# A change to a kernel

A Trainium2 kernel in raw Bass. Each change is traced through the code before it is run; then its result is given, and at the end why.

## The inputs

From the reference program:

~~~python
kernel_name = 'mk_xattn_ffn_d2_seqx_r8_c143a3'
~~~

The reference program's inputs, by name, type and shape:

~~~text
x: float32 [2, 256, 128]
ctx_1024: float32 [2, 512, 128]
mask_BxS2_bf1: bool [2, 512]
L0_xattn_Wq: float32 [128, 128]
L0_xattn_Wk: float32 [128, 128]
L0_xattn_Wv: float32 [128, 128]
L0_xattn_Wo: float32 [128, 128]
L0_xattn_bo: float32 [128]
L0_ffn_W_router: float32 [128, 8]
L0_ffn_b_router: float32 [8]
L0_ffn_W1: float32 [8, 128, 512]
L0_ffn_b1: float32 [8, 512]
L0_ffn_W2: float32 [8, 512, 128]
L0_ffn_b2: float32 [8, 128]
L1_xattn_cos: float32 [512, 32]
L1_xattn_sin: float32 [512, 32]
L1_xattn_ln_lat_g: float32 [128]
L1_xattn_ln_lat_b: float32 [128]
L1_xattn_ln_ctx_g: float32 [128]
L1_xattn_ln_ctx_b: float32 [128]
L1_xattn_Wq: float32 [128, 1024]
L1_xattn_Wkv: float32 [128, 2048]
L1_xattn_Wo: float32 [1024, 128]
L1_xattn_bo: float32 [128]
L1_ffn_weight: float32 [128, 128]
L1_ffn_bias: float32 [128]
~~~

## The kernel

This version passes the check below. Parts that the changes do not touch are left out, as marked.

~~~python
import math
from contextlib import ExitStack
import numpy as np
import concourse.bass as bass
from concourse import mybir
P = 128
B, S, S2, D = 2, 256, 512, 128
T, C = B * S, B * S2
TT, CT = T // P, C // P
QT, KT = S // P, S2 // P
H = 16
DK0 = D // H
DK1 = 64
HALF = DK1 // 2
PAIRS = H // 2
G = H // 4
E, FF, FT = 8, 4 * D, 4
NPART = 3
ROWS = NPART * NPART * DK0
MASK_ROW = ROWS
MAX_ROW = 96
NEG = 1.0e10
EPS = 1e-5
CLIP = 11.0
RING = 8
RING1 = 6
UNITS = B * H
ONE_ONE = float(np.uint32(0x3F803F80).view(np.float32))
MAGIC = 1.5 * 2.0 ** 23
def build(nc, a, out):
    f32, f32r, bf16, u8 = mybir.dt.float32, mybir.dt.float32r, mybir.dt.bfloat16, mybir.dt.uint8
    ALU, ACT, AX = mybir.AluOpType, mybir.ActivationFunctionType, mybir.AxisListType
    ctx = ExitStack()
    with ctx:
        def sb(name, shape, dt=f32):
            return ctx.enter_context(nc.sbuf_tensor(name, shape, dt))
        def over(name, shape, dt, offset):
            return nc.alloc_sbuf_tensor_at(name, shape, dt, offset=offset)
        def next_at():
            return (nc.sbuf_base + 31) // 32 * 32
        def sem(name):
            return ctx.enter_context(nc.semaphore(name))
        k_scr = nc.dram_tensor("k_scr", (B, NPART, P, S2), bf16, kind="Internal").ap()
        q_scr = nc.dram_tensor("q_scr", (B, NPART, P, S), bf16, kind="Internal").ap()
        m_scr = nc.dram_tensor("m_scr", (NPART, C), bf16, kind="Internal").ap()
        reg_k_at = next_at()
        reg_k = sb("reg_k", [P, 8192])
        Ks = reg_k[:, :].bitcast(bf16).rearrange("p (b h t) -> p b h t", b=B, h=H)
        kst0 = over("kst0", [P, H, S2], f32r, reg_k_at)
        reg_q = sb("reg_q", [P, 4096])
        Qs = reg_q[:, :].bitcast(bf16).rearrange("p (b h t) -> p b h t", b=B, h=H)
# ... lines 52 to 61 left out
        kf = reg_z[:, 0:1024]
# ... lines 63 to 81 left out
        ctx_tok = sb("ctx_tok", [P, CT, D])
# ... lines 83 to 87 left out
        yT = sb("yT", [P, T])
        l0w = sb("l0w", [P, 4, D])
# ... lines 90 to 97 left out
        maskb = sb("maskb", [P, C], u8)
        mask16 = sb("mask16", [16, C // 16], u8)
        mval = sb("mval", [16, 2, C // 16])
        mpart = sb("mpart", [16, NPART, C // 16], bf16)
        bias0, bias1, bias2 = (sb(n, [P, D]) for n in ("bias0", "bias1", "bias2"))
        lncol = sb("lncol", [P, 4])
        wr = sb("wr", [P, E])
        brow = sb("brow", [P, E])
        b1 = sb("b1", [P, E, FT])
        b2 = sb("b2", [E, D])
        wf = sb("wf", [P, D])
        ident = sb("ident", [P, P])
        identb = sb("identb", [P, P], bf16)
        ones = sb("ones", [P, P])
        tri = sb("tri", [P, E, E])
        mhalf = sb("mhalf", [P, 1])
        onesb = sb("onesb", [NPART, P], bf16)
        scr1 = sb("scr1", [P, 1])
        st = sb("st", [P, CT, 6])
        mv = sb("mv", [P, CT, 2])
        ve = sb("ve", [P, CT])
        rstd = sb("rstd", [P, CT])
        nmax = sb("nmax", [P, 2 * B, QT * H // 2])
        maxres = sb("maxres", [H, P])
        maxpart = sb("maxpart", [H, 2 * B, NPART, P], bf16)
        rs0 = sb("rs0", [P, TT, H])
        rs1 = sb("rs1", [P, 2, S])
        on0 = rs1[:, :, :].rearrange("p r (h d) -> p (r h) d", h=2 * H).rearrange("p (t h) d -> p t h d", t=TT)
# ... lines 126 to 136 left out
        st2 = [ctx.enter_context(nc.psum_tensor(f"st{i}", [P, 1024], f32)) for i in range(2)]
        b4, b5, b6, b7 = (ctx.enter_context(nc.psum_tensor(f"b{i}", [P, 512], f32)) for i in (4, 5, 6, 7))
        bank = [st2[0][:, 0:512], st2[0][:, 512:1024], st2[1][:, 0:512], st2[1][:, 512:1024],
                b4[:, :], b5[:, :], b6[:, :], b7[:, :]]
# ... lines 141 to 143 left out
        consts = sem("consts")
        pool_step = sem("pool_step")
        stats = sem("stats")
        pow_done = sem("pow_done")
        dve_step = sem("dve_step")
        normed = sem("normed")
        tr = sem("tr")
        k0_ps, q0_ps, v0_ps = sem("k0_ps"), sem("q0_ps"), sem("v0_ps")
        q0_f, v0_sb = sem("q0_f"), sem("v0_sb")
        parts = sem("parts")
        mparts = sem("mparts")
        scr_k, scr_q = sem("scr_k"), sem("scr_q")
        scr_m = sem("scr_m")
        stack = [sem(f"stack{b}") for b in range(B)]
        ctxn = sem("ctxn")
        v1_ps, v1_sb = sem("v1_ps"), sem("v1_sb")
        mx_ps, mx_done = sem("mx_ps"), sem("mx_done")
        misc_ps, misc_done = sem("misc_ps"), sem("misc_done")
        mt_parts = sem("mt_parts")
        max_rows = [sem(f"max_rows{q}") for q in range(2 * B)]
        st_ps, st_exp = sem("st_ps"), sem("st_exp")
        clipped, summed = sem("clipped"), sem("summed")
        pv0, o0_sb = sem("pv0"), sem("o0_sb")
        yT_sb = sem("yT_sb")
# ... lines 168 to 174 left out
        pv1, o1_sb = sem("pv1"), sem("o1_sb")
# ... lines 176 to 179 left out
        order = []
        maxima = [("mx", q, i) for q in range(2 * B) for i in range(H)]
        def next_maxima(n):
            for _ in range(min(n, len(maxima))):
                order.append(maxima.pop(0))
                if order[-1][2] == 1 and order[-1][1]:
                    order.append(("mt", order[-1][1] - 1))
            if order[-1][0] == "st" and ("mt", 2 * B - 1) not in order:
                order.append(("mt", 2 * B - 1))
# ... lines 189 to 223 left out
                order.append(("l1t", 0))
            if n >= B * E - 2:
                order.append(("q1", n - B * E + 2))
        for n in range(UNITS // 2):
            for e in range(2):
                order.append(("s1", 2 * n + e))
                if (n, e) in ((0, 0), (0, 1), (1, 0)):
                    order.append(("ln1", 1, 2 * n + e))
            if n + 2 < UNITS // 2:
                order.append(("q1", n + 2))
            if n:
                order.append(("o1", n - 1))
            if n < G:
                order.append(("ks", G + n))
            if n == 2:
                order.append(("l1t", 1))
            if n == PAIRS + 2:
                order.append(("w1o", 0))
        order += [("w1p", 1), ("o1", UNITS // 2 - 1), ("w1o", 1)]
        misc = {}
        norm = {}
        for item in order:
            if item[0] in ("mt", "t1", "t2", "wo", "yt", "rt", "wt", "b2", "kp", "l1t", "w1o"):
                misc[item] = len(misc) + 1
            if item[0] in ("wo", "w1o") or item[0] == "ln1" and item[2]:
                norm[item] = 3 + len(norm)
        def key_parts(i):
            if i < G:
                return rot[:, i, :, 1, :], rot[:, i, :, 0, :]
            i -= G
            return kround[:, 2 * (i % 2):2 * (i % 2) + 2, :], rk1[:, i // 2 * 2:i // 2 * 2 + 2, i % 2, :]
        def stacked(b, h):
            return kst0[:, h, :] if b == 0 else kst1[h // (H // 2)][:, h % (H // 2), :]
        def stacked_half(b, g, j, part, half):
            r = part * DK1 + half * HALF
            if b == 0:
                return kst0[r:r + HALF, 4 * g + j:4 * g + j + 5:4, :].bitcast(f32)
            return kst1[g // 2][r:r + HALF, j:j + 5:4, :].bitcast(f32)
        @block.sync
        def _(sp):
            def load(dst, src, s):
                sp.dma_start(dst, src).then_inc(s, 16)
            load(x[:, :, :], a["x"].rearrange("t p d -> p t d"), in_x)
            load(ctxT[:, :], a["ctxT"], in_ctxT)
            load(l0w[:, :, :], a["l0w"].rearrange("n p d -> p n d"), in_w0)
            load(ctx_tok[:, :, :], a["ctx"].rearrange("t p d -> p t d"), in_ctx)
            load(mask16[:, :], a["mask"].rearrange("a (p n) -> (a p) n", p=16), in_mask)
            load(maskb[:, :], a["mask"].broadcast_to([P, C]), in_mask)
            sp.wait_ge(mparts, 1)
            sp.dma_start(m_scr.rearrange("j (p n) -> p j n", p=16), mpart[:, :, :]).then_inc(scr_m, 16)
            for b in range(B):
                kp = kparts if b == 0 else kparts1
                qp = qparts if b == 0 else qparts1
                sp.wait_ge(consts, b + 2)
                sp.dma_start(Ks[MAX_ROW:MAX_ROW + NPART, b, :, :].rearrange("j h (k n) -> j (h k) n", n=P),
                             onesb[:, None, :].broadcast_to([NPART, H * KT, P])).then_inc(stack[b], 16)
                if b == 0:
                    sp.wait_ge(scr_m, 16)
                sp.dma_start(Ks[MASK_ROW:MASK_ROW + NPART, b, :, :],
                             m_scr[:, None, b * S2:(b + 1) * S2].broadcast_to([NPART, H, S2])).then_inc(stack[b], 16)
                sp.wait_ge(parts, 2 * b + 1)
                sp.dma_start(k_scr[b].rearrange("j p t -> p j t"), kp).then_inc(scr_k, 16)
                sp.wait_ge(parts, 2 * b + 2)
                sp.dma_start(q_scr[b].rearrange("j p t -> p j t"), qp).then_inc(scr_q, 16)
                sp.wait_ge(scr_k, 16 * (b + 1))
                for i in range(NPART):
                    r = i * NPART * DK0
                    sp.dma_start(Ks[r:r + NPART * DK0, b, :, :],
                                 k_scr[b].rearrange("j (d h) t -> (j d) h t", h=H)).then_inc(stack[b], 16)
                sp.wait_ge(scr_q, 16 * (b + 1))
                for i in range(NPART):
                    r = i * NPART * DK0
                    for j in range(NPART):
                        sp.dma_start(Qs[r + j * DK0:r + (j + 1) * DK0, b, :, :],
                                     q_scr[b, i].rearrange("(d h) t -> d h t", h=H)).then_inc(stack[b], 16)
            for q in range(4):
                load(cosT[32 * q:32 * q + 32, :], a["cosT"], in_rope)
                load(sinT[32 * q:32 * q + 32, :], a["sinT"], in_rope)
            load(wk1[:, :, :], a["wk1"].rearrange("p (n c) -> p n c", n=2 * G), in_wk)
            for q in range(2 * B):
                b, h0 = q // 2, 8 * (q % 2)
# ... lines 305 to 313 left out
            sp.dma_start(wq1, a["wq1"]).then_inc(in_wq, 16)
            sp.wait_ge(st_ps, UNITS)
            for i in range(G // 2):
                sp.wait_ge(kl_sb, 2 * i + 2)
# ... lines 318 to 338 left out
        def _(pool):
            steps = [0]
            def link(ins):
                steps[0] += 1
                ins.then_inc(pool_step, 1)
                pool.wait_ge(pool_step, steps[0])
            nc.gpsimd.memset(mhalf[:, :], -0.5)
            nc.gpsimd.memset(ones[:, :], 1.0)
# ... lines 347 to 350 left out
                                         base=0, pattern=[[-1, P]], channel_multiplier=1))
            link(nc.gpsimd.tensor_copy(identb[:, :], ident[:, :]))
            nc.gpsimd.affine_select(out=tri[:, :, :], in_=tri[:, :, :], compare_op=ALU.is_ge, fill=0.0,
                                    base=-1, pattern=[[1, E], [-1, E]], channel_multiplier=0).then_inc(consts, 1)
            pool.wait_ge(consts, 1)
            powers = [0]
            def power(tiles):
                powers[0] += 1
                pool.wait_ge(stats, powers[0])
                nc.gpsimd.tensor_tensor(rstd[:, 0:tiles], ve[:, 0:tiles], mhalf[:, :].broadcast_to([P, tiles]),
                                        ALU.pow).then_inc(pow_done, 1)
            power(TT)
            pool.wait_ge(in_mask, 32)
            link(nc.gpsimd.tensor_scalar(mval[:, 0, :], mask16[:, :], NEG, NEG, ALU.mult, ALU.subtract))
            link(nc.gpsimd.tensor_copy(mpart[:, 0, :], mval[:, 0, :]))
            link(nc.gpsimd.tensor_tensor(mval[:, 1, :], mval[:, 0, :], mpart[:, 0, :], ALU.subtract))
            link(nc.gpsimd.tensor_copy(mpart[:, 1, :], mval[:, 1, :]))
            nc.gpsimd.tensor_tensor(mpart[:, 2, :], mval[:, 1, :], mpart[:, 1, :], ALU.subtract).then_inc(mparts, 1)
            pool.wait_ge(mparts, 1)
            power(CT)
            pool.wait_ge(pow_done, 2)
            link(nc.gpsimd.memset(reg_q[64:128, 0:2048], ONE_ONE))
            nc.gpsimd.memset(reg_k[64:128, 0:4096], 0.0).then_inc(consts, 1)
            pool.wait_ge(consts, 2)
            link(nc.gpsimd.memset(v0[:, :, :, DK0:DK0 + 1], 1.0))
            link(nc.gpsimd.memset(reg_q[64:128, 2048:4096], ONE_ONE))
            nc.gpsimd.memset(reg_k[64:128, 4096:8192], 0.0).then_inc(consts, 1)
            pool.wait_ge(consts, 3)
            pool.wait_ge(in_small, 16 * 8)
            nc.gpsimd.tensor_tensor(xb[:, :, :], x[:, :, :], bias0[:, None, :].broadcast_to([P, TT, D]),
                                    ALU.add).then_inc(xbias, 1)
            for item in order:
# ... lines 383 to 385 left out
                elif kind == "ln1":
# ... lines 387 to 389 left out
                    if i != 1:
                        continue
                    pool.wait_ge(x_new, B + b + 1)
                    nc.gpsimd.tensor_tensor(xb[:, b * QT:(b + 1) * QT, :], x[:, b * QT:(b + 1) * QT, :],
                                            bias1[:, None, :].broadcast_to([P, QT, D]), ALU.add).then_inc(xbias, 1)
                elif kind == "kp":
                    n = item[1]
                    pool.wait_ge(rot_m, n + 1)
                    for half, op in ((0, ALU.subtract), (1, ALU.add)):
                        src = rot[:, n % G, half, :, :]
                        dst = src[:, 0, :] if n < G else rk1[:, n - G, half, :]
                        nc.gpsimd.tensor_tensor(dst, src[:, 0, :], src[:, 1, :], op).then_inc(rkey_sb, 1)
                elif kind == "s1":
                    u = item[1]
                    pool.wait_ge(clipped, u + 1)
                    if u:
                        pool.wait_ge(summed, u)
                    p4 = prob[:, u % RING1, :].rearrange("p (k q) -> p k q", k=KT)
                    link(nc.gpsimd.tensor_tensor(half_sums, p4[:, 0:2, :], p4[:, 2:4, :], ALU.add))
                    if u >= 4:
                        pool.wait_ge(pv1, (u - 4) // 2 + 1)
                    nc.gpsimd.tensor_tensor(sums[:, u % 4, :], half_sums[:, 0, :], half_sums[:, 1, :],
                                            ALU.add).then_inc(summed, 1)
                elif kind == "w1o":
                    b = item[1]
                    power(QT)
                    pool.wait_ge(x_new, 2 * B + b + 1)
                    nc.gpsimd.tensor_tensor(xb[:, b * QT:(b + 1) * QT, :], x[:, b * QT:(b + 1) * QT, :],
                                            bias2[:, None, :].broadcast_to([P, QT, D]), ALU.add).then_inc(xbias, 1)
        @block.scalar
        def _(act):
            def load(dst, src, s):
                act.dma_start(dst, src).then_inc(s, 16)
            load(wv1, a["wv1"], in_wv)
            load(lncol[:, :], a["lncol"], in_cols)
            for dst, name in ((bias0, "bias0"), (bias1, "bias1"), (bias2, "bias2"), (brow, "brow")):
                load(dst[:, :], a[name].broadcast_to([P, dst.shape[1]]), in_small)
            load(wr[:, :], a["wr"], in_small)
            load(b1[:, :, :], a["b1"], in_small)
            load(b2[:, :], a["b2"], in_small)
            load(wf[:, :], a["wf"], in_small)
            def values(n):
                act.wait_ge(v1_ps, n + 1)
                nc.scalar.activation(v1[:, n // 2, 512 * (n % 2):512 * (n % 2) + 512], bank[n % 4],
                                     ACT.Copy).then_inc(v1_sb, 1)
            act.wait_ge(q0_ps, 1)
            nc.scalar.activation(qf, bank[6], ACT.Copy, scale=1.0 / math.sqrt(DK0)).then_inc(q0_f, 1)
            for i in range(2):
                act.wait_ge(v0_ps, i + 1)
                nc.scalar.activation(v0[:, 4 * i:4 * i + 4, :, 0:DK0],
                                     bank[2 + i].rearrange("p (c h d) -> p c h d", c=4, h=H),
                                     ACT.Copy).then_inc(v0_sb, 1)
            act.wait_ge(in_cols, 16)
            for i in range(2):
                act.wait_ge(tr, 2 + i)
                nc.scalar.activation(ctxT[:, 512 * i:512 * i + 512], bank[i], ACT.Identity,
                                     scale=lncol[:, 2:3], bias=lncol[:, 3:4]).then_inc(ctxn, 1)
            for n in range(CT):
                values(n)
            for item in order:
# ... lines 450 to 452 left out
                elif kind == "st":
                    u = item[1]
                    act.wait_ge(st_ps, u + 1)
                    if u >= RING:
                        act.wait_ge(pv0, u // 4 - 1)
                    nc.scalar.activation(prob[:, u % RING, :], st2[u % 2][:, :], ACT.Exp).then_inc(st_exp, 1)
                elif kind == "rt":
                    b = item[1]
                    act.wait_ge(rt_lg, b + 1)
                    nc.scalar.activation(ex[:, b * QT:(b + 1) * QT, :], lg[:, b * QT:(b + 1) * QT, :],
                                         ACT.Exp).then_inc(rt_ex, 1)
                elif kind == "hid":
                    n = item[1]
                    for f in range(FT):
                        act.wait_ge(h_ps, n * FT + f + 1)
                        if n >= 2:
                            act.wait_ge(y_ps, n - 1)
                        nc.scalar.activation(hT[:, n % 2, f, :], bank[f][:, 0:S], ACT.Relu,
                                             bias=b1[:, n % E, f:f + 1]).then_inc(h_sb, 1)
                elif kind == "l1t":
                    b = item[1]
                    act.wait_ge(misc_ps, misc[item])
                    nc.scalar.activation(yT[:, b * S:(b + 1) * S], bank[7][:, 0:S], ACT.Identity,
                                         scale=lncol[:, 0:1], bias=lncol[:, 1:2]).then_inc(misc_done, 1)
                elif kind == "ks":
                    i = item[1]
                    act.wait_ge(rkey_sb, 2 * i + 2 if i < G else 2 * B * G)
                    if i >= G + 2:
                        act.wait_ge(kst_out[1][i % 2], 16 * 8)
                    rounded, rest = key_parts(i)
                    nc.scalar.activation(rounded.bitcast(f32r), rest, ACT.Copy).then_inc(kh_sb, 1)
                elif kind == "q1":
                    n = item[1]
                    act.wait_ge(q1_ps, n + 1)
                    if n >= 2:
                        act.wait_ge(st_ps, UNITS + 2 * n - 2)
                    nc.scalar.activation(qq[n % 2][:, 0, :], bank[6], ACT.Copy).then_inc(qh_sb, 1)
                elif kind == "s1":
                    u = item[1]
                    act.wait_ge(st_ps, UNITS + u + 1)
                    if u >= RING1:
                        act.wait_ge(pv1, (u - RING1) // 2 + 1)
                        act.wait_ge(summed, u - RING1 + 1)
                    elif u == 0:
                        act.wait_ge(rkey_sb, 2 * B * G)
                    nc.scalar.activation(prob[:, u % RING1, :], st2[u % 2][:, :], ACT.Exp,
                                         scale=DK1 ** -0.5).then_inc(st_exp, 1)
        @block.vector
        def _(dve):
            steps = [0]
            def link(ins):
                steps[0] += 1
                ins.then_inc(dve_step, 1)
                dve.wait_ge(dve_step, steps[0])
            norms = [0]
            def norm_stats(src, first, tiles):
                for t in range(tiles):
                    last = nc.vector.bn_stats(st[:, t, :], src[:, first + t, :])
                link(last)
                for t in range(tiles):
                    last = nc.vector.bn_aggr(mv[:, t, :], st[:, t, :])
                link(last)
                nc.vector.tensor_scalar_add(ve[:, 0:tiles], mv[:, 0:tiles, 1], EPS).then_inc(stats, 1)
            def norm_apply(dst, src, first, tiles):
                norms[0] += 1
                dve.wait_ge(pow_done, norms[0])
                for t in range(tiles):
                    last = nc.vector.tensor_scalar(dst[:, first + t, :], src[:, first + t, :], mv[:, t, 0:1],
                                                   rstd[:, t:t + 1], ALU.subtract, ALU.mult)
                last.then_inc(normed, 1)
            def layer_norm(dst, src, first, tiles):
                norm_stats(src, first, tiles)
                norm_apply(dst, src, first, tiles)
            def split(dst, src, tmp):
                link(nc.vector.tensor_copy(dst[0], src))
                link(nc.vector.tensor_tensor(tmp, src, dst[0], ALU.subtract))
                link(nc.vector.tensor_copy(dst[1], tmp))
                return nc.vector.tensor_tensor(dst[2], tmp, dst[1], ALU.subtract)
            def take(item):
                dve.wait_ge(misc_ps, misc[item])
            dve.wait_ge(in_x, 16)
            layer_norm(y, x, 0, TT)
            dve.wait_ge(in_ctx, 16)
            layer_norm(ctx_tok, ctx_tok, 0, CT)
            dve.wait_ge(tr, 1)
            nc.vector.tensor_copy(yT[:, :], bank[7]).then_inc(yT_sb, 1)
            dve.wait_ge(in_mask, 32)
            for b in range(B):
                dve.wait_ge(k0_ps, b + 1)
                last = nc.vector.tensor_tensor(kf[:, b * S2:(b + 1) * S2], bank[4 + b],
                                               maskb[:, b * S2:(b + 1) * S2], ALU.mult)
            link(last)
            for b in range(B):
                kp = kparts if b == 0 else kparts1
                qp = qparts if b == 0 else qparts1
                split([kp[:, j, :] for j in range(NPART)], kf[:, b * S2:(b + 1) * S2], res).then_inc(parts, 1)
                if b == 0:
                    dve.wait_ge(q0_f, 1)
                dve.wait_ge(parts, 2 * b + 1)
                split([qp[:, j, :] for j in range(NPART)], qf[:, b * S:(b + 1) * S], res2).then_inc(parts, 1)
                dve.wait_ge(parts, 2 * b + 2)
            nc.vector.memset(bank[6], 0.0).then_inc(o0_sb, 1)
            mx = 0
            for item in order:
# ... lines 557 to 563 left out
                elif kind == "mt":
# ... lines 565 to 568 left out
                    link(nc.vector.tensor_copy(dst[:, 0, :], src))
                    nc.vector.tensor_tensor(maxres[:, :], src, dst[:, 0, :], ALU.subtract).then_inc(misc_done, 1)
                    dve.wait_ge(misc_done, misc[item])
                    link(nc.vector.tensor_copy(dst[:, 1, :], maxres[:, :]))
                    nc.vector.tensor_tensor(dst[:, 2, :], maxres[:, :], dst[:, 1, :], ALU.subtract).then_inc(mt_parts, 1)
                elif kind == "pv" and item[2] == KT - 1:
                    g = item[1]
                    dve.wait_ge(pv0, g + 1)
                    if g == 0:
                        dve.wait_ge(stack[1], 16 * 14)
                    nc.vector.tensor_copy(o0[:, g, :], bank[6][:, 0:S]).then_inc(o0_sb, 1)
                elif kind == "t1":
# ... lines 581 to 584 left out
                    nc.vector.tensor_tensor(on0[:, t, :, :], o[:, :, 0:DK0],
                                            rs0[:, t, :, None].broadcast_to([P, H, DK0]), ALU.mult).then_inc(misc_done, 1)
                elif kind == "t2":
                    b = item[1]
                    take(item)
                    nc.vector.tensor_copy(oT0[:, b * S:(b + 1) * S], bank[7][:, 0:S]).then_inc(misc_done, 1)
                elif kind in ("wo", "w1o"):
# ... lines 592 to 608 left out
                    if kind == "w1o":
                        dve.wait_ge(normed, norm[item])
                        nc.vector.tensor_reduce(sc[:, 3 * b:3 * b + 1], y[:, b * QT:(b + 1) * QT, :], AX.XY, ALU.max,
                                                apply_absolute_value=True).then_inc(sc_sb, 1)
                elif kind == "yt":
                    b = item[1]
                    take(item)
                    nc.vector.tensor_copy(yT[:, b * S:(b + 1) * S], bank[7][:, 0:S]).then_inc(misc_done, 1)
                elif kind == "rt":
                    b = item[1]
# ... lines 619 to 689 left out
                elif kind == "ln1":
# ... lines 691 to 693 left out
                    if i == 1:
                        dve.wait_ge(normed, norm[item])
                    if i < 2:
                        norm_stats(y if i else x, b * QT, QT)
                elif kind == "s1":
                    u = item[1]
                    dve.wait_ge(st_exp, UNITS + u + 1)
                    nc.vector.tensor_scalar(prob[:, u % RING1, :], prob[:, u % RING1, :], math.exp(-CLIP),
                                            math.exp(CLIP), ALU.max, ALU.min).then_inc(clipped, 1)
                elif kind == "o1":
# ... lines 704 to 706 left out
                    nc.vector.tensor_tensor(oT1[:, n // PAIRS, n % PAIRS, :],
                                            bank[4 + n % 2][:, 0:S], rs1[:, n % 2, :], ALU.mult).then_inc(o1_sb, 1)
                    if n == 3:
                        nc.vector.tensor_reduce(sc[:, 1:2], wf[:, :], AX.X, ALU.add,
# ... lines 711 to 720 left out
            link(nc.vector.tensor_scalar(qz[:, :, :], y[:, :, :], sc[:, 6:7], MAGIC, ALU.mult, ALU.add))
            nc.vector.tensor_scalar(qzb[:, :, :], qz[:, :, :], MAGIC, -128.0, ALU.subtract, ALU.max).then_inc(qz_sb, 1)
            link(nc.vector.tensor_tensor(sc[:, 7:8], sc[:, 5:6], sc[:, 2:3], ALU.mult))
            dve.wait_ge(qz_ps, 1)
            nc.vector.tensor_scalar(qzT[:, :], bank[4].bitcast(bf16)[:, 0:T], 127.0, None, ALU.min).then_inc(qzT_sb, 1)
            dve.wait_ge(xbias, 1 + 2 * B)
            dve.wait_ge(f_ps, 1)
            nc.vector.scalar_tensor_tensor(out=qz[:, :, :], in0=bank[6].rearrange("p (t d) -> p t d", t=TT),
                                           scalar=sc[:, 7:8], in1=xb[:, :, :], op0=ALU.mult, op1=ALU.add).then_inc(fin, 1)
        @block.tensor
        def _(pe):
            def mm(o, l, r, start=True, stop=True):
                return nc.tensor.matmul(o, l, r, start=start, stop=stop)
            def transposes(src, first, tiles, dst):
                for t in range(tiles):
                    last = nc.tensor.transpose(dst[:, t * P:(t + 1) * P], src[:, first + t, :], ident[:, :])
                return last
            def values(n):
                if n >= 4:
                    pe.wait_ge(v1_sb, n - 3)
                mm(bank[n % 4], ctxT[:, (n // 2) * P:(n // 2 + 1) * P],
                   wv1[:, 512 * (n % 2):512 * (n % 2) + 512]).then_inc(v1_ps, 1)
            def free(item):
                if misc[item] > 1:
                    pe.wait_ge(misc_done, misc[item] - 1)
            pe.wait_ge(in_w0, 16)
            pe.wait_ge(in_ctxT, 16)
            for b in range(B):
                mm(bank[4 + b], l0w[:, 1, :], ctxT[:, b * S2:(b + 1) * S2]).then_inc(k0_ps, 1)
            pe.wait_ge(consts, 1)
            pe.wait_ge(normed, 1)
            transposes(y, 0, TT, bank[7]).then_inc(tr, 1)
            for i in range(2):
                for c in range(4):
                    ct = 4 * i + c
                    last = mm(bank[2 + i][:, c * D:(c + 1) * D], ctxT[:, ct * P:(ct + 1) * P], l0w[:, 2, :])
                last.then_inc(v0_ps, 1)
            pe.wait_ge(yT_sb, 1)
            mm(bank[6], l0w[:, 0, :], yT[:, :]).then_inc(q0_ps, 1)
            pe.wait_ge(normed, 2)
            for i in range(2):
                transposes(ctx_tok, 4 * i, 4, bank[i]).then_inc(tr, 1)
            pe.wait_ge(in_wv, 16)
            pe.wait_ge(v0_sb, 2)
            pe.wait_ge(ctxn, 2)
            for n in range(CT):
                values(n)
            mx = 0
            for item in order:
# ... lines 770 to 772 left out
                if kind == "v1":
                    values(item[1])
                elif kind == "mx":
                    _, q, i = item
                    b, h, t = q // 2, 8 * (q % 2) + i // 2, i % 2
                    if q % 2 == 0 and i == 0:
                        pe.wait_ge(stack[b], 16 * 14)
                    mx += 1
                    if mx > 2:
                        pe.wait_ge(mx_done, mx - 2)
                    mm(bank[4 + mx % 2], Qs[0:MAX_ROW, b, h, t * P:(t + 1) * P], Ks[0:MAX_ROW, b, h, :]).then_inc(mx_ps, 1)
                elif kind == "mt":
                    q = item[1]
# ... lines 786 to 788 left out
                elif kind == "st":
                    u = item[1]
                    b, h = u // H, u % H
                    if u % 8 == 0:
                        pe.wait_ge(max_rows[u // 8], 16 * NPART)
                    if u == 0:
                        pe.wait_ge(v1_sb, 2 * CT)
                    if u >= 2:
                        pe.wait_ge(st_exp, u - 1)
# ... lines 798 to 831 left out
                elif kind in ("yt", "l1t"):
                    b = item[1]
                    pe.wait_ge(normed, norm[("wo", b) if kind == "yt" else ("ln1", b, 2)])
                    transposes(y, b * QT, QT, bank[7]).then_inc(misc_ps, 1)
                elif kind == "rt":
                    b = item[1]
                    pe.wait_ge(in_small, 16 * 8)
                    for t in range(QT):
                        last = mm(bank[7][:, t * E:(t + 1) * E], yT[:, (b * QT + t) * P:(b * QT + t + 1) * P], wr[:, :])
# ... lines 841 to 905 left out
                elif kind == "s1":
# ... lines 907 to 915 left out
                    if u >= 2:
                        pe.wait_ge(st_exp, UNITS + u - 1)
                    for k in range(KT):
                        for part in range(2):
# ... lines 920 to 922 left out
                elif kind == "o1":
# ... lines 924 to 926 left out
                    if n >= 2:
                        pe.wait_ge(o1_sb, n - 1)
                    elif n == 0:
                        pe.wait_ge(y_acc, B * E)
# ... lines 931 to 937 left out
                    for e in range(2):
                        last = mm(dst[64 * e:64 * e + 64, S:2 * S], ones[:, 0:64], sums[:, (2 * n + e) % 4, :])
                    last.then_inc(pv1, 1)
                elif kind == "w1p":
                    pe.wait_ge(misc_done, misc[("w1o", 1)] - 1)
                    pe.wait_ge(ql_sb, UNITS // 2)
                    pe.wait_ge(o1_sb, UNITS // 2 - 1)
                    for t in range(QT):
                        for p in range(PAIRS - 1):
                            mm(bank[7 - t][:, 0:D], oT1[:, 1, p, t * P:(t + 1) * P], wo1[:, p, :],
                               start=(p == 0), stop=False)
                elif kind == "w1o":
                    b = item[1]
                    if b == 0:
                        pe.wait_ge(in_wo, 16)
                        pe.wait_ge(sc_sb, 1)
                        mm(bank[7][:, S:S + 1], ones[:, :], sc[:, 1:2])
                    pe.wait_ge(o1_sb, PAIRS * (b + 1))
                    for t in range(QT):
                        if b == 1:
# ... lines 958 to 963 left out
                    last.then_inc(misc_ps, 1)
            pe.wait_ge(misc_done, len(misc))
            for b in range(B):
                pe.wait_ge(sc_sb, 2 + b)
# ... lines 968 to 977 left out
def kernel(**inputs):
# ... lines 979 to 1002 left out
    aps = {n: nc.dram_tensor("in_" + n, a.shape, mybir.dt.from_np(a.dtype), kind="ExternalInput").ap()
           for n, a in arrays.items()}
    out = nc.dram_tensor("out_0", (TT, P, D), mybir.dt.float32, kind="ExternalOutput").ap()
# ... lines 1006 to 1009 left out
~~~

## The check

Each version is built for the chip and then run in the instruction-level simulator with its race detector on. The run must end, and the outputs must be finite and agree with the reference within bounds. A version can fail by a data race, a semaphore race, a deadlock, NaN or inf, wrong values, a read of memory that it has not written, or a refusal by the build. The simulator fills memory that was never written with NaN and refuses most reads of bytes that still belong to an earlier tile. The race detector takes semaphore waits and drains, with what follows from them, as order. Queue order serves between TensorE's matmuls and transposes, except in the row-tile case below; on another engine it does not order a compute instruction's write after an earlier compute instruction's read, whatever the distance. It also counts as data races, when nothing orders them, two engines on one PSUM bank and 32-partition quadrant, reads included; two matmuls from different row tiles of one tiling mode into one bank and quadrant; and two Pool instructions in which different Q7 cores both read or both write the same 16 partitions, the cores being counted from each operand's start partition. A wait on an engine's compute instruction covers its earlier compute instructions. Most reads of SBUF or PSUM bytes last written under another tensor's name are refused, padding included.

## Change 1, to the kernel above

~~~diff
--- before.py
+++ after.py
@@ -113,10 +113,11 @@
         mhalf = sb("mhalf", [P, 1])
         onesb = sb("onesb", [NPART, P], bf16)
         scr1 = sb("scr1", [P, 1])
-        st = sb("st", [P, CT, 6])
-        mv = sb("mv", [P, CT, 2])
-        ve = sb("ve", [P, CT])
-        rstd = sb("rstd", [P, CT])
+        st = sb("st", [P, CT + TT, 6])
+        mv = sb("mv", [P, CT + TT, 2])
+        ve = sb("ve", [P, CT + TT])
+        rstd = sb("rstd", [P, CT + TT])
+        shift = sb("shift", [P, CT])
         nmax = sb("nmax", [P, 2 * B, QT * H // 2])
         maxres = sb("maxres", [H, P])
         maxpart = sb("maxpart", [H, 2 * B, NPART, P], bf16)
@@ -155,6 +156,7 @@
         scr_k, scr_q = sem("scr_k"), sem("scr_q")
         scr_m = sem("scr_m")
         stack = [sem(f"stack{b}") for b in range(B)]
+        ctx_shift, ctx_normed = sem("ctx_shift"), sem("ctx_normed")
         ctxn = sem("ctxn")
         v1_ps, v1_sb = sem("v1_ps"), sem("v1_sb")
         mx_ps, mx_done = sem("mx_ps"), sem("mx_done")
@@ -227,10 +229,12 @@
         for n in range(UNITS // 2):
             for e in range(2):
                 order.append(("s1", 2 * n + e))
-                if (n, e) in ((0, 0), (0, 1), (1, 0)):
-                    order.append(("ln1", 1, 2 * n + e))
+                if n == 0 and e == 0:
+                    order.append(("ln1", 1, 0))
             if n + 2 < UNITS // 2:
                 order.append(("q1", n + 2))
+            if n < 2:
+                order.append(("ln1", 1, n + 1))
             if n:
                 order.append(("o1", n - 1))
             if n < G:
@@ -239,14 +243,14 @@
                 order.append(("l1t", 1))
             if n == PAIRS + 2:
                 order.append(("w1o", 0))
-        order += [("w1p", 1), ("o1", UNITS // 2 - 1), ("w1o", 1)]
+        order += [("w1p", 0, 3), ("o1", UNITS // 2 - 1), ("w1p", 3, PAIRS - 1), ("w1o", 1)]
         misc = {}
         norm = {}
         for item in order:
             if item[0] in ("mt", "t1", "t2", "wo", "yt", "rt", "wt", "b2", "kp", "l1t", "w1o"):
                 misc[item] = len(misc) + 1
             if item[0] in ("wo", "w1o") or item[0] == "ln1" and item[2]:
-                norm[item] = 3 + len(norm)
+                norm[item] = 2 + len(norm)
         def key_parts(i):
             if i < G:
                 return rot[:, i, :, 1, :], rot[:, i, :, 0, :]
@@ -264,38 +268,46 @@
             def load(dst, src, s):
                 sp.dma_start(dst, src).then_inc(s, 16)
             load(x[:, :, :], a["x"].rearrange("t p d -> p t d"), in_x)
+            load(ctx_tok[:, :, :], a["ctx"].rearrange("t p d -> p t d"), in_ctx)
+            load(l0w[:, :, :], a["l0w"].rearrange("n p d -> p n d"), in_w0)
             load(ctxT[:, :], a["ctxT"], in_ctxT)
-            load(l0w[:, :, :], a["l0w"].rearrange("n p d -> p n d"), in_w0)
-            load(ctx_tok[:, :, :], a["ctx"].rearrange("t p d -> p t d"), in_ctx)
+            load(maskb[:, :], a["mask"].broadcast_to([P, C]), in_mask)
             load(mask16[:, :], a["mask"].rearrange("a (p n) -> (a p) n", p=16), in_mask)
-            load(maskb[:, :], a["mask"].broadcast_to([P, C]), in_mask)
-            sp.wait_ge(mparts, 1)
-            sp.dma_start(m_scr.rearrange("j (p n) -> p j n", p=16), mpart[:, :, :]).then_inc(scr_m, 16)
+            for dst, name in ((bias0, "bias0"), (bias1, "bias1"), (bias2, "bias2"), (brow, "brow")):
+                load(dst[:, :], a[name].broadcast_to([P, dst.shape[1]]), in_small)
+            load(wr[:, :], a["wr"], in_small)
+            load(b1[:, :, :], a["b1"], in_small)
+            load(b2[:, :], a["b2"], in_small)
+            load(wf[:, :], a["wf"], in_small)
             for b in range(B):
                 kp = kparts if b == 0 else kparts1
                 qp = qparts if b == 0 else qparts1
+                def stack_part(i):
+                    r = i * NPART * DK0
+                    sp.dma_start(Ks[r:r + NPART * DK0, b, :, :],
+                                 k_scr[b].rearrange("j (d h) t -> (j d) h t", h=H)).then_inc(stack[b], 16)
+                    for j in range(NPART):
+                        sp.dma_start(Qs[r + j * DK0:r + (j + 1) * DK0, b, :, :],
+                                     q_scr[b, i].rearrange("(d h) t -> d h t", h=H)).then_inc(stack[b], 16)
+                sp.wait_ge(parts, 2 * b + 1)
+                sp.dma_start(k_scr[b].rearrange("j p t -> p j t"), kp).then_inc(scr_k, 16)
+                sp.wait_ge(parts, 2 * b + 2)
+                sp.dma_start(q_scr[b].rearrange("j p t -> p j t"), qp).then_inc(scr_q, 16)
+                if b == 0:
+                    sp.wait_ge(mparts, 1)
+                    sp.dma_start(m_scr.rearrange("j (p n) -> p j n", p=16), mpart[:, :, :]).then_inc(scr_m, 16)
+                sp.wait_ge(scr_k, 16 * (b + 1))
+                sp.wait_ge(scr_q, 16 * (b + 1))
+                for i in range(NPART - 1):
+                    stack_part(i)
                 sp.wait_ge(consts, b + 2)
+                stack_part(NPART - 1)
                 sp.dma_start(Ks[MAX_ROW:MAX_ROW + NPART, b, :, :].rearrange("j h (k n) -> j (h k) n", n=P),
                              onesb[:, None, :].broadcast_to([NPART, H * KT, P])).then_inc(stack[b], 16)
                 if b == 0:
                     sp.wait_ge(scr_m, 16)
                 sp.dma_start(Ks[MASK_ROW:MASK_ROW + NPART, b, :, :],
                              m_scr[:, None, b * S2:(b + 1) * S2].broadcast_to([NPART, H, S2])).then_inc(stack[b], 16)
-                sp.wait_ge(parts, 2 * b + 1)
-                sp.dma_start(k_scr[b].rearrange("j p t -> p j t"), kp).then_inc(scr_k, 16)
-                sp.wait_ge(parts, 2 * b + 2)
-                sp.dma_start(q_scr[b].rearrange("j p t -> p j t"), qp).then_inc(scr_q, 16)
-                sp.wait_ge(scr_k, 16 * (b + 1))
-                for i in range(NPART):
-                    r = i * NPART * DK0
-                    sp.dma_start(Ks[r:r + NPART * DK0, b, :, :],
-                                 k_scr[b].rearrange("j (d h) t -> (j d) h t", h=H)).then_inc(stack[b], 16)
-                sp.wait_ge(scr_q, 16 * (b + 1))
-                for i in range(NPART):
-                    r = i * NPART * DK0
-                    for j in range(NPART):
-                        sp.dma_start(Qs[r + j * DK0:r + (j + 1) * DK0, b, :, :],
-                                     q_scr[b, i].rearrange("(d h) t -> d h t", h=H)).then_inc(stack[b], 16)
             for q in range(4):
                 load(cosT[32 * q:32 * q + 32, :], a["cosT"], in_rope)
                 load(sinT[32 * q:32 * q + 32, :], a["sinT"], in_rope)
@@ -354,12 +366,18 @@
                                     base=-1, pattern=[[1, E], [-1, E]], channel_multiplier=0).then_inc(consts, 1)
             pool.wait_ge(consts, 1)
             powers = [0]
-            def power(tiles):
+            def power(tiles, first=0):
                 powers[0] += 1
                 pool.wait_ge(stats, powers[0])
-                nc.gpsimd.tensor_tensor(rstd[:, 0:tiles], ve[:, 0:tiles], mhalf[:, :].broadcast_to([P, tiles]),
-                                        ALU.pow).then_inc(pow_done, 1)
-            power(TT)
+                nc.gpsimd.tensor_tensor(rstd[:, first:first + tiles], ve[:, first:first + tiles],
+                                        mhalf[:, :].broadcast_to([P, tiles]), ALU.pow).then_inc(pow_done, 1)
+            link(nc.gpsimd.memset(reg_q[64:128, 0:2048], ONE_ONE))
+            power(TT, CT)
+            pool.wait_ge(pow_done, 1)
+            power(CT)
+            pool.wait_ge(pow_done, 2)
+            nc.gpsimd.memset(reg_k[64:128, 0:4096], 0.0).then_inc(consts, 1)
+            pool.wait_ge(consts, 2)
             pool.wait_ge(in_mask, 32)
             link(nc.gpsimd.tensor_scalar(mval[:, 0, :], mask16[:, :], NEG, NEG, ALU.mult, ALU.subtract))
             link(nc.gpsimd.tensor_copy(mpart[:, 0, :], mval[:, 0, :]))
@@ -367,11 +385,6 @@
             link(nc.gpsimd.tensor_copy(mpart[:, 1, :], mval[:, 1, :]))
             nc.gpsimd.tensor_tensor(mpart[:, 2, :], mval[:, 1, :], mpart[:, 1, :], ALU.subtract).then_inc(mparts, 1)
             pool.wait_ge(mparts, 1)
-            power(CT)
-            pool.wait_ge(pow_done, 2)
-            link(nc.gpsimd.memset(reg_q[64:128, 0:2048], ONE_ONE))
-            nc.gpsimd.memset(reg_k[64:128, 0:4096], 0.0).then_inc(consts, 1)
-            pool.wait_ge(consts, 2)
             link(nc.gpsimd.memset(v0[:, :, :, DK0:DK0 + 1], 1.0))
             link(nc.gpsimd.memset(reg_q[64:128, 2048:4096], ONE_ONE))
             nc.gpsimd.memset(reg_k[64:128, 4096:8192], 0.0).then_inc(consts, 1)
@@ -422,16 +435,15 @@
                 act.dma_start(dst, src).then_inc(s, 16)
             load(wv1, a["wv1"], in_wv)
             load(lncol[:, :], a["lncol"], in_cols)
-            for dst, name in ((bias0, "bias0"), (bias1, "bias1"), (bias2, "bias2"), (brow, "brow")):
-                load(dst[:, :], a[name].broadcast_to([P, dst.shape[1]]), in_small)
-            load(wr[:, :], a["wr"], in_small)
-            load(b1[:, :, :], a["b1"], in_small)
-            load(b2[:, :], a["b2"], in_small)
-            load(wf[:, :], a["wf"], in_small)
             def values(n):
                 act.wait_ge(v1_ps, n + 1)
                 nc.scalar.activation(v1[:, n // 2, 512 * (n % 2):512 * (n % 2) + 512], bank[n % 4],
                                      ACT.Copy).then_inc(v1_sb, 1)
+            act.wait_ge(ctx_shift, 1)
+            for c in range(CT):
+                last = nc.scalar.activation(ctx_tok[:, c, :], ctx_tok[:, c, :], ACT.Identity, scale=rstd[:, c:c + 1],
+                                            bias=shift[:, c:c + 1])
+            last.then_inc(ctx_normed, 1)
             act.wait_ge(q0_ps, 1)
             nc.scalar.activation(qf, bank[6], ACT.Copy, scale=1.0 / math.sqrt(DK0)).then_inc(q0_f, 1)
             for i in range(2):
@@ -505,20 +517,20 @@
                 ins.then_inc(dve_step, 1)
                 dve.wait_ge(dve_step, steps[0])
             norms = [0]
-            def norm_stats(src, first, tiles):
+            def norm_stats(src, first, tiles, at=CT):
                 for t in range(tiles):
-                    last = nc.vector.bn_stats(st[:, t, :], src[:, first + t, :])
+                    last = nc.vector.bn_stats(st[:, at + t, :], src[:, first + t, :])
                 link(last)
                 for t in range(tiles):
-                    last = nc.vector.bn_aggr(mv[:, t, :], st[:, t, :])
+                    last = nc.vector.bn_aggr(mv[:, at + t, :], st[:, at + t, :])
                 link(last)
-                nc.vector.tensor_scalar_add(ve[:, 0:tiles], mv[:, 0:tiles, 1], EPS).then_inc(stats, 1)
-            def norm_apply(dst, src, first, tiles):
+                nc.vector.tensor_scalar_add(ve[:, at:at + tiles], mv[:, at:at + tiles, 1], EPS).then_inc(stats, 1)
                 norms[0] += 1
-                dve.wait_ge(pow_done, norms[0])
+            def norm_apply(dst, src, first, tiles, which=None):
+                dve.wait_ge(pow_done, which or norms[0])
                 for t in range(tiles):
-                    last = nc.vector.tensor_scalar(dst[:, first + t, :], src[:, first + t, :], mv[:, t, 0:1],
-                                                   rstd[:, t:t + 1], ALU.subtract, ALU.mult)
+                    last = nc.vector.tensor_scalar(dst[:, first + t, :], src[:, first + t, :], mv[:, CT + t, 0:1],
+                                                   rstd[:, CT + t:CT + t + 1], ALU.subtract, ALU.mult)
                 last.then_inc(normed, 1)
             def layer_norm(dst, src, first, tiles):
                 norm_stats(src, first, tiles)
@@ -531,20 +543,22 @@
             def take(item):
                 dve.wait_ge(misc_ps, misc[item])
             dve.wait_ge(in_x, 16)
-            layer_norm(y, x, 0, TT)
+            norm_stats(x, 0, TT)
             dve.wait_ge(in_ctx, 16)
-            layer_norm(ctx_tok, ctx_tok, 0, CT)
+            norm_stats(ctx_tok, 0, CT, at=0)
+            norm_apply(y, x, 0, TT, which=1)
+            dve.wait_ge(pow_done, 2)
+            nc.vector.scalar_tensor_tensor(out=shift[:, :], in0=mv[:, 0:CT, 0], scalar=-1.0, in1=rstd[:, 0:CT],
+                                           op0=ALU.mult, op1=ALU.mult).then_inc(ctx_shift, 1)
             dve.wait_ge(tr, 1)
             nc.vector.tensor_copy(yT[:, :], bank[7]).then_inc(yT_sb, 1)
             dve.wait_ge(in_mask, 32)
             for b in range(B):
-                dve.wait_ge(k0_ps, b + 1)
-                last = nc.vector.tensor_tensor(kf[:, b * S2:(b + 1) * S2], bank[4 + b],
-                                               maskb[:, b * S2:(b + 1) * S2], ALU.mult)
-            link(last)
-            for b in range(B):
                 kp = kparts if b == 0 else kparts1
                 qp = qparts if b == 0 else qparts1
+                dve.wait_ge(k0_ps, b + 1)
+                link(nc.vector.tensor_tensor(kf[:, b * S2:(b + 1) * S2], bank[4 + b],
+                                             maskb[:, b * S2:(b + 1) * S2], ALU.mult))
                 split([kp[:, j, :] for j in range(NPART)], kf[:, b * S2:(b + 1) * S2], res).then_inc(parts, 1)
                 if b == 0:
                     dve.wait_ge(q0_f, 1)
@@ -755,9 +769,10 @@
                     ct = 4 * i + c
                     last = mm(bank[2 + i][:, c * D:(c + 1) * D], ctxT[:, ct * P:(ct + 1) * P], l0w[:, 2, :])
                 last.then_inc(v0_ps, 1)
-            pe.wait_ge(yT_sb, 1)
-            mm(bank[6], l0w[:, 0, :], yT[:, :]).then_inc(q0_ps, 1)
-            pe.wait_ge(normed, 2)
+                if i == 0:
+                    pe.wait_ge(yT_sb, 1)
+                    mm(bank[6], l0w[:, 0, :], yT[:, :]).then_inc(q0_ps, 1)
+            pe.wait_ge(ctx_normed, 1)
             for i in range(2):
                 transposes(ctx_tok, 4 * i, 4, bank[i]).then_inc(tr, 1)
             pe.wait_ge(in_wv, 16)
@@ -941,9 +956,9 @@
                 elif kind == "w1p":
                     pe.wait_ge(misc_done, misc[("w1o", 1)] - 1)
                     pe.wait_ge(ql_sb, UNITS // 2)
-                    pe.wait_ge(o1_sb, UNITS // 2 - 1)
+                    pe.wait_ge(o1_sb, PAIRS + item[2])
                     for t in range(QT):
-                        for p in range(PAIRS - 1):
+                        for p in range(item[1], item[2]):
                             mm(bank[7 - t][:, 0:D], oT1[:, 1, p, t * P:(t + 1) * P], wo1[:, p, :],
                                start=(p == 0), stop=False)
                 elif kind == "w1o":
~~~

### Trace

1. Hunks in order.
 - Allocation: `st`, `mv`, `ve`, `rstd` grow from CT=8 to CT+TT=12 slots; new `shift` [P,8]. About 200 bytes per partition.
 - New semaphores `ctx_shift`, `ctx_normed`.
 - - `order`: the b=1 `ln1` items 1 and 2 move; `w1p` becomes (0,3) and (3,7); `norm` numbering starts at 2.
 - SP: loads reordered, the eight `in_small` loads come here; stacking DMAs reordered around `consts`, `mparts`.
 - Pool: `power(tiles, first=0)`; the start runs `power(TT, CT)`, then `power(CT)`; memsets of `reg_q` and `reg_k` move earlier.
 - ACT: small loads leave; the context normalise is done here in place.
 - DVE: `norm_stats(..., at=CT)`, `norm_apply` reads slots CT+t; `shift` is computed; `kf` is made per batch.
 - PE: q0 goes between the v0 halves; `ctx_normed` replaces `normed` 2; `w1p` takes a range.

2. SP counts. `in_small` gets 4+4=8 DMAs, so 16*8 is still met. `stack[b]` gets three `stack_part` calls of 1+3 DMAs plus ones and mask: 14, matching `pe.wait_ge(stack[b], 16 * 14)`. `scr_k` and `scr_q` are waited before any part is read back.

3. Do early stack writes collide with the Pool memsets? Parts 0 and 1 write rows 0..23 and 24..47; the memsets cover rows 64..127. Part 2 writes 48..71 and comes after `sp.wait_ge(consts, b + 2)`. The `reg_q` memset is linked before the `reg_k` memset that raises `consts`, so both are covered. The mask (72..74) and max (96..98) rows also follow that wait. For b=1, `consts` 3 plays the same part. Aliases in lines 52 to 61 are left out.

4. Is there a deadlock at the start? DVE raises `stats` 1 and 2 after the loads; Pool answers with `pow_done` 1 and 2. DVE applies y (`normed` 1) and raises `ctx_shift`. PE has done k0, transposes y, does v0 half 0, then waits `yT_sb`, which DVE gives after `tr` 1. ACT waits `ctx_shift`, normalises, then waits `q0_ps`. PE reaches `ctx_normed` after q0 and v0 half 1. SP waits on `parts` 1 and 2, which need, besides DVE's earlier steps, `in_mask`, `k0_ps` and `q0_f`; `mparts` comes from Pool after `consts` 2 and needs no SP wait. No cycle.

5. ACT's in-place normalise: it reads `ctx_tok` (DMA, waited by DVE through `in_ctx`), `rstd[:, 0:8]` (Pool, waited by DVE as `pow_done` 2) and `shift` (DVE). All three precede the increment of `ctx_shift`, so the one wait carries them, along with DVE's reads in `bn_stats`. The formula is x*rstd + (-mean*rstd), which is right. PE transposes after `ctx_normed`, so those bytes are ordered.

6. DVE start: x statistics use slots 8..11 and context statistics 0..7, so neither overwrites the other. `norm_apply(y, x, 0, TT, which=1)` reads `rstd[:, 8:12]`, filled by `power(TT, CT)`. `kf` for b=1 is now written after b=0's split, in its own columns 512..1023, and linked. `res` is reused after `dve.wait_ge(parts, 2 * b + 2)`. Order is kept.

7. PE banks: q0 in bank 6 between v0 in banks 2 and 3; ACT reads bank 6 after `q0_ps`, bank 2+i after `v0_ps` i+1. Transposes use banks 0 and 1, and `values` waits `v0_sb` 2 and `ctxn` 2. No two engines meet on a bank there.

8. `w1p`: the first range waits `o1_sb` ≥ 8+3=11, meaning n=8,9,10, the pairs p=0..2 it reads. The second waits 15, pairs 3..6. Only p=0 starts the group, and the intervening `o1` 15 writes bank 5, not 7 or 6. Closed.

9. Norm counts: `normed` is now raised once at the start, so the first later norm is the second; `2 + len(norm)` agrees. `norms[0]` counts statistics instead of applies: third statistics, `pow_done` 3. In the printed b=1 order no other norm item falls between an `ln1` and its successor.

10. Which slots do the later norms use? `norm_stats(y if i else x, b * QT, QT)` in `ln1` passes no `at`, so it writes `ve[:, 8:10]`. `norm_apply` always reads `mv[:, CT + t]` and `rstd[:, CT + t:CT + t + 1]`, that is slots 8 and 9. Does Pool fill `rstd[:, 8:10]`? The printed `w1o` branch says `power(QT)`, and the diff leaves it alone; with `first=0` it reads `ve[:, 0:2]` and writes `rstd[:, 0:2]`. Other Pool calls are in left-out lines 383 to 389, but `first` is a new parameter and no hunk touches those lines, so they cannot pass it.

11. Followed through: after the start, `rstd[:, 8:10]` keeps the values of the first x norm, token tiles 0 and 1. Each later norm subtracts its fresh mean from `mv[:, 8:10]` but multiplies by this stale factor. For b=1 it even belongs to other tokens; for the second norm of y, whose input is already normalised, the right factor is near 1 and the stale one is x's.

12. Does that show as a race or NaN? The Pool instruction waits `stats`, and DVE waits `pow_done`, so accesses are ordered. Slots 0:2 of `ve` were written by the context norm, so the powers are finite. Slots 8 and 9 of `rstd` were written at the start, so nothing unwritten is read. The semaphore counts still match, so nothing hangs.

13. Forecast: ordering, counts and initialisation hold on the printed lines, but every layer norm after the first pair scales by a stale reciprocal deviation. It enters the router logits, expert inputs, attention queries and the final norm, deterministically on every schedule. Finite outputs off from the reference are expected; the remaining doubt is how wide the bound is.

Verdict before the run: it gives wrong values (chance of passing: 4 in 100).

### Result

The version failed with a data race.

~~~text
PsumBankConflict: PSUM bank conflict (core 0): PE WRITE(b5) and the earlier DVE READ(b5) both use PSUM bank 5, partitions 0-31, and nothing orders them: the earlier instruction is DVE instruction #42 and engine PE is only synchronized with DVE instructions through #41.
Prior Instruction I-1086 : DVE TensorTensor wait:S[k0_ps]>=2 out=[dt.float32@reg_z_set+512:[[4096, 128], [1, 512]]] in=[dt.float32@b5_set:[[512, 128], [1, 512]], dt.uint8@maskb_set+512:[[1024, 128], [1, 512]]] op=AluOpType.mult  update:S[dve_step]++1
Current Instruction I-1832 :  PE Matmult wait:S[stack0]>=224 out=[dt.float32@b5_set:[[512, 128], [1, 512]]] in=[dt.bfloat16@reg_k_set:[[16384, 96], [1, 512]], dt.bfloat16@reg_q_set:[[8192, 96], [1, 128]]] start_tensor_calc=True stop_tensor_calc=True tile_size=(128, 128) tile_position=(0, 0)  update:S[mx_ps]++1
~~~

## Trying a fix

The message pairs the first `mx` matmul, I-1832, writing b5 because `mx` is 1 and the bank is `4 + mx % 2`, with DVE #42, I-1086, the `kf` multiply for b=1 that reads b5. PE is synchronized only through #41, the last `split` of b=0. Its wait `stack0` >= 224 rests on `parts` 1 and 2. Formerly both `kf` multiplies preceded those; the per-batch `kf` loop moved the b=1 read behind them, and `mx_done` is not waited before `mx` 3. PE needs an order after that read. `parts` 3 follows it and already exists, so the per-batch order can stay. Apart from this, step 10 of the trace found that later norms read slots from CT on while `power(QT)` fills slot 0 on; making CT the default also serves any left-out call.

~~~diff
--- before.py
+++ after.py
@@ -367,5 +367,5 @@
             pool.wait_ge(consts, 1)
             powers = [0]
-            def power(tiles, first=0):
+            def power(tiles, first=CT):
                 powers[0] += 1
                 pool.wait_ge(stats, powers[0])
@@ -375,5 +375,5 @@
             power(TT, CT)
             pool.wait_ge(pow_done, 1)
-            power(CT)
+            power(CT, 0)
             pool.wait_ge(pow_done, 2)
             nc.gpsimd.memset(reg_k[64:128, 0:4096], 0.0).then_inc(consts, 1)
@@ -792,4 +792,5 @@
                     b, h, t = q // 2, 8 * (q % 2) + i // 2, i % 2
                     if q % 2 == 0 and i == 0:
+                        pe.wait_ge(parts, 2 * B - 1)
                         pe.wait_ge(stack[b], 16 * 14)
                     mx += 1
~~~

`parts` 3 is raised after the linked read of b5 and needs nothing from an `mx` matmul, so it orders the write without a cycle. `parts` 4 follows DVE's own wait for 3, so the count is safe. With CT as default, the later powers fill the slots that `norm_apply` reads, while the context call names slot 0. Left-out lines may hide another order that the reordered start removed, yet the printed counts agree, so passing is likely. Chance of passing: 84 in 100.

The patched version passed the check.

The run confirms that the patched version meets the check; it was not run on a chip. The `parts` wait cures the bank 5 race. It gives up overlap of the first `mx` with batch 1's k `split`; a semaphore raised on the `kf` multiply would order less. For b=1 it adds nothing, since `stack[1]` already follows `parts` 3. No run tested the `power` hunks alone, and their reach into left-out calls is likely, not shown.

## Why change 1 failed

The message gives the rule, and the Trainium skill's PSUM page agrees: a PE write and a DVE read on one bank and quadrant collide if simultaneous. Before the change, `link(last)` put both bank reads ahead of `parts` 1. An overwrite before the read would also corrupt the keys. On a chip, DVE would likely finish the read during the q scratch DMA round trip, so harm is possible but timing-dependent, and not run.

The trace in hindsight. Step 6 went wrong. It says "`kf` for b=1 is now written after b=0's split" and concludes "Order is kept", having checked only `kf` columns and `res`, not the PSUM operand `bank[4 + b]` or its next writer. Step 7 listed banks 6, 2, 3, 0 and 1 and never reached the `mx` branch, where the printed `mm(bank[4 + mx % 2], ...)` and its wait on `stack[b]` showed the gap.

Step 13 is false where it says that ordering holds on the printed lines.

Steps 10 and 11 found a separate fault, which the code supports. Its numerical effect was not run, since the race stopped the check and the patched version mends both faults together: `def power(tiles, first=CT)` moves the later calls to slot 8, and `power(CT, 0)` keeps the context norm at 0.

To carry over. When a change moves a PSUM access later on its engine, find the next access by another engine to that bank and quadrant. Check that its waits, directly or through a chain, still rest on the moved access itself or on a later compute instruction or drain of that engine.
